# A change to a kernel

A Trainium2 kernel in raw Bass. Each change is traced through the code before it is run; then its result is given, and at the end why.

## The inputs

The reference program's inputs, by name, type and shape:

~~~text
L0_attn_x: float32 [16, 256, 128]
L0_attn_ln_g: float32 [128]
L0_attn_ln_b: float32 [128]
L0_attn_w_qkv: float32 [1024, 128]
L0_attn_w_out: float32 [128, 512]
L0_ffn_router_w: float32 [128, 8]
L0_ffn_router_b: float32 [8]
L0_ffn_sw1: float32 [128, 256]
L0_ffn_sb1: float32 [256]
L0_ffn_sw2: float32 [256, 128]
L0_ffn_sb2: float32 [128]
L0_ffn_rw1: float32 [8, 128, 256]
L0_ffn_rb1: float32 [8, 256]
L0_ffn_rw2: float32 [8, 256, 128]
L0_ffn_rb2: float32 [8, 128]
L1_attn_ln_w: float32 [128]
L1_attn_ln_b: float32 [128]
L1_attn_uv_w: float32 [640, 128]
L1_attn_uv_b: float32 [640]
L1_attn_gamma: float32 [2, 128]
L1_attn_beta: float32 [2, 128]
L1_attn_w: float32 [127]
L1_attn_o_w: float32 [128, 256]
L1_attn_o_b: float32 [128]
L1_ffn_gate_w: float32 [32, 128]
L1_ffn_gate_bias: float32 [32]
L1_ffn_expert_gate: float32 [32, 64, 128]
L1_ffn_expert_up: float32 [32, 64, 128]
L1_ffn_expert_down: float32 [32, 128, 64]
L1_ffn_shared_gate: float32 [128, 128]
L1_ffn_shared_up: float32 [128, 128]
L1_ffn_shared_down: float32 [128, 128]
~~~

## The kernel

This version passes the check below. Parts that the changes do not touch are left out, as marked.

~~~python
from contextlib import ExitStack
import numpy as np
import concourse.bass as bass
from concourse import mybir
F32 = mybir.dt.float32
F32R = mybir.dt.float32r
BF16 = mybir.dt.bfloat16
ALU = mybir.AluOpType
ACT = mybir.ActivationFunctionType
AX_X = mybir.AxisListType.X
P = 128
SEQS, SEQ, D = 16, 256, 128
G = 2
TOK = G * SEQ
TILES = TOK // P
STEPS = SEQS // G
LAST = STEPS - 1
HEADS, DH, WINDOW = 8, 64, 128
PAIRS = HEADS // 2
UNITS = PAIRS * G
# ... lines 21 to 25 left out
RING = 4
# ... lines 27 to 41 left out
    def at(self, s, i=None):
        done = s * self.per_step + (self.per_step if i is None else i + 1)
        return self.sem, done * self.unit
# ... lines 45 to 54 left out
        self.engine, self.met = engine, {}
    def wait_ge(self, sem, value):
        if value > self.met.get(sem, 0):
            self.met[sem] = value
            self.engine.wait_ge(sem, value)
def two_layers(nc, A, out):
    pe, act, dve, pool, sp = nc.tensor, nc.scalar, nc.vector, nc.gpsimd, nc.sync
    with ExitStack() as ctx:
        def sb(name, shape, dt=F32):
            return ctx.enter_context(nc.sbuf_tensor(name, shape, dt))
        def semaphore(name):
            return ctx.enter_context(nc.semaphore("s_" + name))
        def event(name, per_step=1, unit=1):
            return Event(semaphore(name), per_step, unit)
# ... lines 69 to 75 left out
        wide = sb("wide", [P, PAIRS, TOK])
        wqk_whole, wv_whole = wide[:, 0, :], wide[:, 1, :]
        uvw_whole = wide[:, 2:4, :].rearrange("p a t -> p (a t)")[:, 0:5 * P]
        for name, whole in (("wqk", wqk_whole), ("wv", wv_whole), ("uvw", uvw_whole)):
            weights[name] = (whole, A[name])
        rope0 = weight("rope0", [P, 4, SEQ])
# ... lines 82 to 84 left out
        wb = sb("wb", [P, 2 * RING, TOK])
# ... lines 86 to 93 left out
        rope1 = weight("rope1", [P, 2, SEQ])
# ... lines 95 to 97 left out
        relb = weight("relb", [P, 2, SEQ], bass.AP(tensor=A["wext"].tensor, offset=0,
                                                   ap=[[1, P], [P, 2], [1, SEQ]]))
# ... lines 100 to 121 left out
        lg0 = sb("lg0", [P, TILES, E0])
        mx0 = sb("mx0", [P, TILES])
        pr0 = sb("pr0", [P, TILES, E0])
        sm0 = sb("sm0", [P, TILES])
        top0 = sb("top0", [P, TILES, 8])
        mr0 = sb("mr0", [P, TILES, E0])
        wr0 = sb("wr0", [P, E0, TILES])
        wt0 = sb("wt0", [E0, TOK])
        qka = sb("qka", [P, 2, TOK])
        qks = sb("qks", [P, 2, TOK])
        rtmp = sb("rtmp", [P, 2, TOK])
        qr = sb("qr", [P, PAIRS, TOK])
        kr = sb("kr", [P, PAIRS, TOK])
        vr = sb("vr", [P, TILES, HEADS, DH])
        nmax = sb("nmax", [P, 3, 4])
        pw = sb("pw", [P, 2, 4, SEQ])
        pt = sb("pt", [P, 2, 8, P])
        den = sb("den", [P, 3, 4])
        rden = sb("rden", [P, TILES, HEADS])
        atc = sb("atc", [P, 4, TOK])
        hid = pw[:, :, :, :].rearrange("p r (a b) k -> p (r a) (b k)", b=2)
        z0r = y1r
        lay = pt[:, 1, 4:8, :].rearrange("p a q -> p (a q)")
        wden = pt[0:HEADS, 0, 4:8, :].rearrange("p a q -> p (a q)")
        acc0 = lay
        out0 = [[(y0r if s else x1s)[:, :, :].rearrange("p t d -> p (t d)"),
                 pt[:, 0, 4:8, :].rearrange("p a q -> p (a q)")] for s in range(STEPS)]
        def rows_of(ap):
            return ap.rearrange("p (t d) -> p t d", d=D)
        z1r = orow = rows_of(wide[:, 3, :])
        er1 = sb("er1", [P, TILES * E1])
        sc1 = sb("sc1", [P, TILES, E1])
        ch1 = sb("ch1", [P, TILES, E1])
        top = sb("top", [P, TILES * GROUPS, 8])
# ... lines 156 to 165 left out
        def half_pt(r):
            return pt[:, r, 0:4, :].rearrange("p a q -> p (a q)")
        ut = [[wide[:, 3, :], atc[:, 3, :]] if s else [half_pt(0), half_pt(1)] for s in range(STEPS)]
        kk = [(pw[:, 0, :, :] if s else qks[:, :, :].rearrange("p a (b k) -> p (a b) k", k=SEQ)).rearrange(
            "p (g j) k -> p g j k", g=G) for s in range(STEPS)]
        qa1, qs1 = qka, qks
        vrow = [rtmp[:, g, :].rearrange("p (b e) -> p b e", e=GE) for g in range(G)]
        gu = sb("gu", [P, 2, TOK])
        y1f = [pw[:, 1, 2:4, :].rearrange("p a k -> p (a k)") if s else gu[:, 0, :] for s in range(STEPS)]
        bs = gu[:, 1, :]
        sgl = wide[:, 0:3, :]
        hh = [atc[:, n, :] for n in range(3)] + [
            pt[:, n // 2, 4 * (n % 2):4 * (n % 2) + 4, :].rearrange("p a q -> p (a q)") for n in range(3)]
        ps = ctx.enter_context(nc.psum_tensor("ps", [P, 8, 512], F32))
        scratch0 = nc.dram_tensor("scratch0", (E0, TOK), F32).ap()
        scratch2 = nc.dram_tensor("scratch2", (HEADS, TOK), F32).ap()
        scratch1 = nc.dram_tensor("scratch1", (E1, TOK), F32).ap()
        def bank(k):
            return ps[:, k, :]
        SCORE_RING = (2, 3, 4, 5, 6)
        VALUE_BANK = 1
        TURN_BANKS = (0, 7)
        UPS0 = (4, 5)
        UPS1 = (0, 1, 4, 5)
        ACC = 7
        DOWNS0 = (0, 1)
        def score_bank(u, par):
            return SCORE_RING[(2 * u + par) % 5]
        def affine(s, i):
            return qa1[:, i, :] if s else bank((6, 2)[i])
        def columns0(s):
            return yc[0 if s == 0 else 1]
        def columns1(s):
            return yc[1 if s == LAST else 0]
        LOADED = {n: semaphore("w_" + n) for n in weights}
        X = [event("x_even", 1, 16), event("x_odd", 1, 16)]
        OUT = event("out", 1, 16)
        SCRATCH0, SCRATCH1, SCRATCH2 = (event(n, 1, 16) for n in ("scratch0", "scratch1", "scratch2"))
        DEN_WIDE = event("den_wide", 2, 16)
        WB = [semaphore(f"wb{k}") for k in range(RING)]
        STAGED = [semaphore(f"staged{k}") for k in range(2)]
        CONSTANTS, IDENT, SHORT_IDENT = event("constants"), event("ident"), event("short_ident")
        VARIANCE, RSTD = [event("variance0"), event("variance1")], [event("rstd0"), event("rstd1")]
        SHIFT = [event("shift0"), event("shift1")]
        Y0_ROWS, Z0_ROWS, Y1_ROWS, Z1_ROWS = (event(n) for n in ("y0_rows", "z0_rows", "y1_rows", "z1_rows"))
        Y0_TURNED, Z0_TURNED, Y1_TURNED, Z1_TURNED = (event(n) for n in (
            "y0_turned", "z0_turned", "y1_turned", "z1_turned"))
        Y0_HIGH, Y0_LOW, Y1_COLS, Y1_HIGH, Y1_LOW = (event(n) for n in (
            "y0_high", "y0_low", "y1_cols", "y1_high", "y1_low"))
        Z0_HIGH, Z0_COLS, Z0_LOW, Z1_HIGH, Z1_COLS, Z1_LOW = (event(n) for n in (
            "z0_high", "z0_cols", "z0_low", "z1_high", "z1_cols", "z1_low"))
        WQK_SPLIT, WV_SPLIT, UVW_SPLIT = event("wqk_split"), event("wv_split"), event("uvw_split")
# ... lines 218 to 225 stand in the diff
            "logits0", "logits0_rows", "logits0_less", "exp0", "weights0", "weights0_turned", "wt0"))
        UP0, GELU, DOWN0 = (event(n, 2 * (E0 + 1)) for n in ("up0", "gelu", "down0"))
        WEIGHTED0, ADDED0 = event("weighted0", E0), event("added0", E0 - 2)
        ATTENTION_OUT, JOINED0 = event("attention_out"), event("joined0")
        LAY0, ROWS0, X1, X1S = event("lay0"), event("rows0"), event("x1"), event("x1s")
        LOGITS1, TANH1, WEIGHTS1, WEIGHTS1_TURNED, WT1 = (
            event(n) for n in ("logits1", "tanh1", "weights1", "weights1_turned", "wt1"))
        UV, UV_SILU, AFFINE, SWAPPED1, TURNED1, ROPED1 = (event(n, k) for n, k in (
            ("uv", 3), ("uv_silu", 3), ("affine", 2), ("swapped1", 2), ("turned1", 2), ("roped1", 2)))
        V1, V1_BIASED, V1_SILU, QK1, KERNEL1, KV1, GATED = (event(n, 2) for n in (
            "v1", "v1_biased", "v1_silu", "qk1", "kernel1", "kv1", "gated"))
        GATE, SILU, UP, HH_WEIGHED, DOWN = (event(n, CH1 + 1) for n in (
            "gate", "silu", "up", "hh_weighed", "down"))
        HH_POOL, HH_DVE = event("hh_pool", CH1 - 2), event("hh_dve", 2)
        GATED_OUT, LAY1, ROWS1, OUT_ROWS = event("gated_out"), event("lay1"), event("rows1"), event("out_rows")
        HIGH, LOW = event("high"), event("low", 13)
# ... lines 242 to 244 left out
        def wb_layer1(n, s):
            return WB[n % RING], 16 * min(s + 2, STEPS) + 64 * s + 32 * (n // RING + 1)
# ... lines 247 to 252 left out
        def seqs(ap):
            return ap.rearrange("p (g t) -> p g t", g=G)
        def table(rope, i):
            return spread(rope[:, i, :], [(0, G), (1, SEQ)])
# ... lines 257 to 266 left out
            half = gu[:, n % 2, :].rearrange("p (c k) -> p c k", k=P)[:, 0:chunks, :]
            src = A["sgu"] if name == "sgu" else A[name][:, c:c + 4, :]
            parts = [sgu[:, part, :, :] if name == "sgu" else {"eg": eg, "eu": eu}[name][:, part, c:c + 4, :]
                     for part in range(2)]
            return half, src, parts
        def sp_program():
            w = Waits(sp)
            sp.dma_start(xin[:, 0, :, :], A["x"][0]).then_inc(*X[0].one)
            for n, name in enumerate(load_order):
                if n % 2 == 0:
                    load(sp, name)
            sp.dma_start(xin[:, 1, :, :], A["x"][1]).then_inc(*X[1].one)
            def stage(n):
                if n >= 2:
# ... lines 281 to 287 stand in the diff
                    w.wait_ge(*WT0.at(s))
                for k in range(RING):
                    w.wait_ge(*(wb_layer0(k, 0) if s == 1 else wb_layer1(RING + k, s - 2)) if s else (WB[k], 0))
                if s:
                    by_token = bass.AP(tensor=scratch0.tensor, offset=0, ap=[[1, P], [P, E0 * TILES]])
                    with nc.allow_non_contiguous_dma(reason="a weight of 4 bytes goes to each row"):
# ... lines 294 to 299 stand in the diff
                for k in range(RING):
                    if s == 1:
                        w.wait_ge(*WEIGHTED0.at(0, 2 * k + 1))
                    elif s:
                        w.wait_ge(*HH_WEIGHED.at(s - 2, 1 + 2 * (RING + k) + 1))
                    src = bass.AP(tensor=scratch0.tensor, offset=2 * k * TOK,
                                  ap=[[0, P], [TOK, 2], [1, TOK]])
                    sp.dma_start(wb[:, 2 * k:2 * k + 2, :], src).then_inc(WB[k], 16)
            def weights_layer1(s, n):
# ... lines 309 to 314 stand in the diff
                    w.wait_ge(*HH_WEIGHED.at(s, 1 + 2 * (n - RING) + 1))
                elif s < LAST:
                    w.wait_ge(*WEIGHTED0.at(s + 1, 2 * k + 1))
                else:
                    w.wait_ge(*HH_WEIGHED.at(s - 1, 1 + 2 * (RING + k) + 1))
                for par in range(2):
                    src = bass.AP(tensor=scratch1.tensor, offset=(4 * n + par) * TOK,
                                  ap=[[0, 64], [2 * TOK, 2], [1, TOK]])
                    sp.dma_start(wb[64 * par:64 * par + 64, 2 * k:2 * k + 2, :], src).then_inc(WB[k], 16)
            def denominators(s):
                w.wait_ge(*DEN_COPIED.at(s))
                w.wait_ge(*DEN_WIDE.at(s - 1))
                sp.dma_start(scratch2, wden).then_inc(*SCRATCH2.one)
                w.wait_ge(*SCRATCH2.at(s))
# ... lines 329 to 336 left out
                for par in range(2):
                    src = bass.AP(tensor=scratch2.tensor, offset=par * TOK,
                                  ap=[[0, 64], [2 * TOK, PAIRS], [1, TOK]])
                    sp.dma_start(wide[64 * par:64 * par + 64, :, :], src).then_inc(*DEN_WIDE.one)
            def output(s):
                w.wait_ge(*OUT_ROWS.at(s))
                sp.dma_start(out[s], orow[:, :, :]).then_inc(*OUT.one)
            for s in range(STEPS):
                if s == 0:
                    stage(0)
                    stage(1)
                    stage(2)
                    stage(3)
                    stage(4)
# ... lines 351 to 356 stand in the diff
                    stage(6)
                denominators(s)
                if s:
                    for n in range(RING):
                        weights_layer1(s - 1, n)
                if s + 2 < STEPS:
                    w.wait_ge(*X1.at(s))
                    sp.dma_start(xin[:, s % 2, :, :], A["x"][s + 2]).then_inc(*X[s % 2].one)
# ... lines 365 to 373 stand in the diff
            w = Waits(pe)
            freed = {}
            def take(k):
                if k in freed:
                    w.wait_ge(*freed[k])
            def turn_rows(src, k, done, emptied):
                take(k)
                for t in range(TILES):
                    m = pe.transpose(bank(k)[:, t * P:(t + 1) * P], src[:, t, :], ident[:, :])
                m.then_inc(*done.one)
                freed[k] = emptied
            def long_product(k, high, low, moving):
                pe.matmul(bank(k), high, moving[:, 0, :], start=True, stop=False)
                pe.matmul(bank(k), high, moving[:, 1, :], start=False, stop=False)
# ... lines 388 to 400 left out
            def project(s, p, k):
# ... lines 402 to 409 left out
                freed[k] = (ROPED if s else STRAIGHT).at(s, p)
            def values(s, t, k):
# ... lines 412 to 417 left out
                freed[k] = VALUE_ROWS.at(s, t)
            def scores(s, u):
                p, g = u // G, u % G
                banks = [score_bank(u, par) for par in range(2)]
# ... lines 422 to 428 left out
                for qt in range(2):
                    for par, b in enumerate(banks):
                        rows = slice(64 * par, 64 * par + 64)
                        q0 = g * SEQ + qt * P
                        m = pe.matmul(ps[:, b, qt * SEQ:(qt + 1) * SEQ], qr[rows, p, q0:q0 + P],
                                      kr[rows, p, g * SEQ:(g + 1) * SEQ], start=False, stop=True,
                                      skip_group_check=True)
                m.then_inc(*SCORES.one)
                for par, b in enumerate(banks):
                    freed[b] = EXPS.at(s, 2 * u + par)
            def turn(s, u, par):
                k = TURN_BANKS[par]
                w.wait_ge(*EXPS.at(s, 2 * u + par))
                take(k)
                for j in range(4):
                    kt, qt = j // 2, j % 2
                    m = pe.transpose(bank(k)[:, j * P:(j + 1) * P],
# ... lines 446 to 463 stand in the diff
                for t in range(TILES):
                    m = pe.transpose(bank(k)[0:HEADS, t * P:(t + 1) * P], rden[:, t, :], ident[:, :])
                m.then_inc(*DEN_TURNED.one)
                freed[k] = DEN_COPIED.at(s)
            def logits0(s, k):
                w.wait_ge(*Y0_LOW.at(s))
                w.wait_ge(*LOW.at(0, SPLIT_RW0))
                take(k)
                for t in range(TILES):
                    c, rows = 2 * E0 * t, slice(t * P, (t + 1) * P)
                    pe.matmul(bank(k)[:, c:c + 2 * E0], columns0(s)[:, 0, rows],
                              rw0[:, :, :].rearrange("p a e -> p (a e)"), start=True, stop=False,
                              skip_group_check=True)
                    m = pe.matmul(bank(k)[:, c:c + E0], columns0(s)[:, 1, rows], rw0[:, 0, :],
                                  start=False, stop=True, skip_group_check=True)
                m.then_inc(*LOGITS0.one)
                freed[k] = LOGITS0_ROWS.at(s)
            def turn_weights0(s, k):
# ... lines 482 to 486 left out
                freed[k] = WT0.at(s)
# ... lines 488 to 490 left out
            def up0_half(s, e, c):
# ... lines 492 to 498 left out
                freed[k] = GELU.at(s, n)
            def down0(s, e):
# ... lines 501 to 509 left out
                freed[k] = JOINED0.at(s) if e == E0 else WEIGHTED0.at(s, e)
            def attention_out(s):
                w.wait_ge(LOADED["wo0"], 16)
                w.wait_ge(*NORMALISED.at(s))
                for c in range(4):
                    m = pe.matmul(bank(ACC), wo0[:, c, :], atc[:, c, :], start=False, stop=c == 3)
                m.then_inc(*ATTENTION_OUT.one)
            def rows0(s, k):
# ... lines 518 to 522 left out
                freed[k] = X1.at(s)
            def rows1(s, k):
# ... lines 525 to 529 left out
                freed[k] = OUT_ROWS.at(s)
            def logits1(s, k):
# ... lines 532 to 538 left out
                freed[k] = TANH1.at(s)
            def turn_weights1(s, k):
# ... lines 541 to 545 left out
                freed[k] = WT1.at(s)
            def uv(s, c, i, k):
# ... lines 548 to 554 left out
                freed[k] = UV_SILU.at(s, i)
            def v1(s, h, k):
# ... lines 557 to 564 left out
                freed[k] = V1_BIASED.at(s, h)
            def qk1(s, g, k):
                w.wait_ge(*ROPED1.at(s, 1))
                take(k)
                for jb in range(2):
                    j0 = g * SEQ + jb * P
                    m = pe.matmul(bank(k)[:, jb * SEQ:(jb + 1) * SEQ], qa1[:, 1, j0:j0 + P],
                                  qa1[:, 0, g * SEQ:(g + 1) * SEQ], start=True, stop=True)
                m.then_inc(*QK1.one)
                freed[k] = KERNEL1.at(s, g)
            def kv1(s, g, k):
# ... lines 576 to 578 left out
                for ec in range(2):
                    for jb in range(2):
                        m = pe.matmul(bank(k)[:, ec * SEQ:(ec + 1) * SEQ],
# ... lines 582 to 584 left out
                freed[k] = GATED.at(s, g)
            def up1(s, c):
# ... lines 587 to 593 left out
                freed[bg] = SILU.at(s, c + 1)
                take(bu)
                long_product(bu, *upw, columns1(s)).then_inc(*UP.one)
                freed[bu] = HH_WEIGHED.at(s, c + 1)
            def down1(s, c):
# ... lines 599 to 602 left out
                    take(ACC)
                pe.matmul(bank(ACC), sd[:, :] if c < 0 else ed[:, c, :], hh[(c + 1) % len(hh)], start=c < 0,
                          stop=c == CH1 - 1).then_inc(*DOWN.one)
                freed[ACC] = LAY1.at(s)
            def gated_out(s):
                w.wait_ge(LOADED["wo1"], 16)
                w.wait_ge(*GATED.at(s, 1))
                for ec in range(2):
                    m = pe.matmul(bank(ACC), wo1[:, ec, :], gu[:, ec, :], start=False, stop=False)
                m.then_inc(*GATED_OUT.one)
            def attention(s):
                first, second = s == 0, s == 1
                if first:
                    scores(s, 0)
# ... lines 617 to 627 stand in the diff
                    if u == 0 and s > 1:
# ... lines 629 to 636 stand in the diff
                        turn_weights0(s, score_bank(5, 1))
                    if u == 4 and second:
                        turn_z1(0, score_bank(4, 1))
                    if u == 5 and second:
                        uv(0, 2, 0, 3)
                    if u == 6 and second:
                        uv(0, 0, 1, 4)
                        v1(0, 0, 5)
                    if u == 6 and not second:
                        up0_half(s, E0, 0)
                    if u == 7 and not second:
                        up0_half(s, E0, 1)
                if second:
                    uv(0, 1, 2, 0)
# ... lines 651 to 657 stand in the diff
                    up0_half(s, 0, 0)
                up0_half(s, 0, 1)
            def experts0(s):
                x, n, more = s - 1, s + 1, s < LAST
                down0(s, E0)
                up0(s, 1)
                if more:
                    turn_z0(n, 3)
                down0(s, 0)
                up0(s, 2)
                if more:
                    project(n, 0, 2)
                down0(s, 1)
                up0(s, 3)
# ... lines 672 to 700 left out
                if s == 0:
                    scores(n, 0)
                down0(s, 7)
                if s == 0:
                    scores(n, 1)
# ... lines 706 to 740 left out
            def experts1(s):
                x, n, more = s - 1, s + 1, s < LAST
# ... lines 743 to 788 left out
                if more:
                    scores(n, 0)
# ... lines 791 to 794 left out
                if more:
                    scores(n, 1)
# ... lines 797 to 817 left out
            up1(LAST, -1)
            up1(LAST, 0)
            down1(LAST, -1)
            up1(LAST, 1)
            gated_out(LAST)
            up1(LAST, 2)
            for c in range(CH1):
                down1(LAST, c)
                if c + 3 < CH1:
                    up1(LAST, c + 3)
            rows1(LAST, 4)
        def act_program():
# ... lines 830 to 833 left out
            def copy(dst, src, done):
                act.activation(dst, src, ACT.Copy).then_inc(*done.one)
# ... lines 836 to 840 left out
            def y0_high(s, k):
                w.wait_ge(*Y0_TURNED.at(s))
                copy(columns0(s)[:, 0, :], bank(k), Y0_HIGH)
            def y1_cols(s, k):
# ... lines 845 to 847 left out
                copy(y1f[s], bank(k), Y1_COLS)
            def y1_high(s):
                w.wait_ge(*Y1_COLS.at(s))
                if s < LAST:
                    w.wait_ge(*UP.at(s - 1))
                copy(columns1(s)[:, 0, :], y1f[s], Y1_HIGH)
# ... lines 854 to 859 left out
            def value_rows(s, t, k):
                w.wait_ge(*VALUES.at(s, t))
                w.wait_ge(*WEIGHED.at(s - 1))
                copy(vr[:, t, :, 0:DH], bank(k).rearrange("p (h d) -> p h d", d=DH), VALUE_ROWS)
            def exps(s, u, par):
                w.wait_ge(*MAXIMA.at(s, u))
                w.wait_ge(*(INVERTED.at(s, u - 3) if u >= 3 else INVERTED.at(s - 1)))
                if u >= 2:
                    w.wait_ge(*TRANSPOSED.at(s, 2 * (u - 2) + par))
                elif s == 1:
                    w.wait_ge(*DOWN0.at(0))
                for qt in range(2):
                    j = 2 * par + qt
                    m = act.activation(
# ... lines 874 to 885 stand in the diff
            def exp0(s):
                w.wait_ge(*LOGITS0_LESS.at(s))
                act.activation(pr0[:, :, :], lg0[:, :, :], ACT.Exp).then_inc(*EXP0.one)
            def wt0_copy(s, k):
                w.wait_ge(*WEIGHTS0_TURNED.at(s))
                copy(wt0[:, :], bank(k)[0:E0, :], WT0)
            def gelu(s, e):
                for c in range(2):
                    gelu_half(s, e, c)
            def gelu_half(s, e, c):
                n = 2 * place0(e) + c
                w.wait_ge(*UP0.at(s, n))
                if n < 4:
                    w.wait_ge(*TRANSPOSED.at(s, 2 * 6 + n))
# ... lines 900 to 922 left out
            def y1_rows(s):
                normalise(1, 0, s, y1r, x1, Y1_ROWS)
            def z1_rows(s):
                w.wait_ge(*NORMALISED.at(s))
                normalise(1, 1, s, z1r, x1, Z1_ROWS)
            def tanh1(s, k):
                w.wait_ge(*LOGITS1.at(s))
                act.activation(er1[:, :], bank(k)[:, 0:TILES * E1], ACT.Tanh, scale=0.5).then_inc(*TANH1.one)
            def wt1_copy(s, k):
                w.wait_ge(*WEIGHTS1_TURNED.at(s))
                w.wait_ge(*SCRATCH1.at(s - 1))
                copy(wt1[:, :], bank(k)[0:E1, :], WT1)
            def uv_silu(s, c, i, dst, k):
                w.wait_ge(*UV.at(s, i))
# ... lines 937 to 943 stand in the diff
                w.wait_ge(*UV_SILU.at(s, 0))
                w.wait_ge(*QK1.at(s - 1))
                if s == 0:
                    w.wait_ge(*V1_BIASED.at(0))
                for i in range(2):
                    act.activation(affine(s, i), bs[:, :], ACT.Identity, bias=cols[:, C_BETA + i:C_BETA + i + 1],
                                   scale=cols[:, C_GAMMA + i:C_GAMMA + i + 1]).then_inc(*AFFINE.one)
            def v1_silu(s, h):
                w.wait_ge(*V1_BIASED.at(s, h))
                act.activation(vrow[h][:, :, :], vrow[h][:, :, :], ACT.Silu).then_inc(*V1_SILU.one)
            def silu(s, c):
                w.wait_ge(*GATE.at(s, c + 1))
                if c >= 2:
                    w.wait_ge(*hh_event(s, c - 3))
                else:
                    if s < LAST:
                        w.wait_ge(*NORMALISED.at(s + 1))
                    if s:
                        w.wait_ge(*hh_event(s - 1, (14, 15, 13)[c + 1]))
                act.activation(sgl[:, (c + 1) % 3, :], bank(UPS1[2 * ((c + 1) % 2)]), ACT.Silu).then_inc(*SILU.one)
            def attention(s):
                first, second = s == 0, s == 1
                if first or second:
                    exps(s, 0, 0)
# ... lines 968 to 976 stand in the diff
                    if u == 6 and first:
                        wt0_copy(s, score_bank(5, 1))
# ... lines 979 to 1005 stand in the diff
                    affine1(0)
            def experts0(s):
                x, n, more = s - 1, s + 1, s < LAST
                if more:
                    z0_rows(n)
                gelu(s, 1)
                if more:
                    z0_cols(n, 3)
                gelu(s, 2)
                gelu(s, 3)
                if s > 1:
                    wt1_copy(x, 6)
                gelu(s, 4)
                gelu(s, 5)
# ... lines 1020 to 1052 left out
            def experts1(s):
                x, n, more = s - 1, s + 1, s < LAST
# ... lines 1055 to 1073 left out
                uv_silu(s, 1, 2, ut[s][1], 3)
                silu(x, 7)
                tanh1(s, 2)
                silu(x, 8)
                v1_silu(s, 0)
                silu(x, 9)
                v1_silu(s, 1)
                if not more:
                    y1_high(s)
                for c in range(10, 15):
                    silu(x, c)
                if not more:
                    wt1_copy(s, 6)
                silu(x, 15)
# ... lines 1088 to 1093 stand in the diff
            act.activation(short_ident[:, :], ident[:, :], ACT.Identity).then_inc(*SHORT_IDENT.one)
            z0_rows(0)
            y0_rows(0)
            z0_cols(0, 6)
            y0_high(0, 7)
            for t, k in enumerate((4, 5, 4, 5)):
                value_rows(0, t, k)
            for s in range(STEPS):
                attention(s)
                if s == 1:
                    experts0_and_chain1(s)
                else:
                    experts0(s)
                if s:
                    experts1(s)
            for c in range(-1, CH1):
                silu(LAST, c)
            lay1(LAST)
        def dve_program():
# ... lines 1113 to 1171 left out
                    w.wait_ge(*TURNED_K.at(s, p))
                    dve.tensor_tensor(kr[:, p, :], kr[:, p, :], rtmp[:, h, :], ALU.add).then_inc(*ROPED_K.one)
                w.wait_ge(*TURNED_Q.at(s, p))
                dve.tensor_tensor(qr[:, p, :], bank(k) if s else qka[:, h, :], qr[:, p, :],
                                  ALU.add).then_inc(*ROPED.one)
            def maxima(s, u):
                first, second = score_bank(u, 0), score_bank(u, 1)
                w.wait_ge(*SCORES.at(s, u))
                w.wait_ge(*(EXPS.at(s, 2 * (u - 3) + 1) if u >= 3 else EXPS.at(s - 1)))
                parts = [(first, 0, 2)] if second == first + 1 else [(first, 0, 1), (second, 1, 1)]
                for b, i, n in parts:
                    m = dve.tensor_reduce(
                        nmax[:, u % 3, 2 * i:2 * i + 2 * n],
                        ps[:, b:b + n, :].rearrange("p b (q k) -> p (b q) k", k=SEQ), AX_X, ALU.max, negate=True)
# ... lines 1186 to 1193 stand in the diff
                                bank(TURN_BANKS[par])).then_inc(*PT.one)
            def invert(s, u):
                p, g = u // G, u % G
                w.wait_ge(*EXPS.at(s, 2 * u + 1))
                if u == 0:
                    w.wait_ge(*DEN_TURNED.at(s - 1))
                dve.reciprocal(rden[:, 2 * g:2 * g + 2, 2 * p:2 * p + 2].rearrange("p q h -> p h q"),
                               den[:, u % 3, :].rearrange("p (h q) -> p h q", q=2)).then_inc(*INVERTED.one)
            def rank(gt, eq, rk, value, n):
                other = spread(value, [(n, TILES), (0, n), (1, n)])
                self_ = spread(value, [(n, TILES), (1, n), (0, n)])
                dve.tensor_tensor(gt[:, :, :, :], other, self_, ALU.is_gt)
                own(dve.tensor_tensor(eq[:, :, :, :], other, self_, ALU.is_equal))
                own(dve.tensor_tensor(eq[:, :, :, :], eq[:, :, :, :],
                                      spread(tri[:, :, :], [(0, TILES), (E0, n), (1, n)]), ALU.mult))
                own(dve.tensor_tensor(gt[:, :, :, :], gt[:, :, :, :], eq[:, :, :, :], ALU.add))
                own(dve.tensor_reduce(rk[:, :], gt[:, :, :, :].rearrange("p t e f -> p (t e) f"),
# ... lines 1211 to 1230 left out
            def route0_weights(s):
                w.wait_ge(*EXP0.at(s))
                w.wait_ge(*SCRATCH0.at(s - 1))
                own(dve.tensor_reduce(sm0[:, :], pr0[:, :, :], AX_X, ALU.add))
                own(dve.reciprocal(mx0[:, :], sm0[:, :]))
                own(dve.tensor_tensor(pr0[:, :, :], pr0[:, :, :], spread(mx0[:, :], [(1, TILES), (0, E0)]),
                                      ALU.mult))
                dve.scalar_tensor_tensor(
                    out=wr0[:, :, :].rearrange("p e t -> p t e"), in0=mr0[:, :, :], scalar=TAKEN, in1=pr0[:, :, :],
                    op0=ALU.is_equal, op1=ALU.mult).then_inc(*WEIGHTS0.one)
            def weigh0(s, e):
# ... lines 1242 to 1244 left out
                if e == 0:
                    w.wait_ge(*WEIGHED.at(s))
# ... lines 1247 to 1270 left out
            def out_rows(s, k):
# ... lines 1272 to 1274 left out
                w.wait_ge(*GATED.at(min(s + 1, LAST)))
# ... lines 1276 to 1318 left out
            def v1_bias(s, h, k):
                w.wait_ge(LOADED["vb"], 16)
                w.wait_ge(*V1.at(s, h))
                w.wait_ge(*ROPED_K.at(min(s + 1, LAST)))
# ... lines 1323 to 1330 left out
            flipped = bass.AP(tensor=r.tensor, offset=r.offset + SEQ - 1,
                              ap=[list(r.ap[0]), [SEQ, 2], [-1, SEQ]])
            def kernel1(s, g, k):
                w.wait_ge(LOADED["relb"], 16)
                w.wait_ge(*QK1.at(s, g))
                own(dve.scalar_tensor_tensor(
                    out=kk[s][:, g, :, :], in0=bank(k).rearrange("p (j i) -> p j i", i=SEQ),
# ... lines 1338 to 1341 left out
            def gate1(s, g, k):
# ... lines 1343 to 1347 left out
                for ec in range(2):
                    m = dve.tensor_tensor(
                        gu[:, ec, g * SEQ:(g + 1) * SEQ], bank(k)[:, ec * SEQ:(ec + 1) * SEQ],
                        ut[s][ec][:, g * SEQ:(g + 1) * SEQ], ALU.mult)
                m.then_inc(*GATED.one)
            def weighted(s, c):
# ... lines 1354 to 1362 left out
                w.wait_ge(*wb_layer1(c // 2, s))
                dve.tensor_tensor(hh[h], bank(k), wb[:, c % (2 * RING), :], ALU.mult).then_inc(*HH_WEIGHED.one)
# ... lines 1365 to 1370 left out
            def attention(s):
                first, second = s == 0, s == 1
                if first:
                    maxima(s, 0)
                    maxima(s, 1)
                    route0_logits(0, 6)
                    rope_out(s, 1, 3)
                    rope_in(s, 3, 1)
                for u in range(UNITS):
                    pt_copy(s, u, 0)
                    pt_copy(s, u, 1)
                    if u < UNITS - 2:
                        maxima(s, u + 2)
                    if u == 0 and s > 1:
                        out_rows(s - 2, 1)
                    invert(s, u)
                    if u == 0 and second:
                        x1_rows(0, score_bank(0, 1))
# ... lines 1389 to 1395 stand in the diff
                    if u == 2 and first:
                        route0_less(s)
                    if u == 4 and first:
                        route0_weights(s)
                    if u == 5 and first:
                        variance0(1)
                    if u == 4 and second:
                        z1_low(0, score_bank(4, 1))
                    if u == 6 and second:
                        v1_bias(0, 0, 5)
                if second:
                    v1_bias(0, 1, 2)
                    variance0(2)
                if first:
                    shifts(0, 1)
            def experts0(s):
                x, n, first, more = s - 1, s + 1, s == 0, s < LAST
# ... lines 1413 to 1436 left out
                if first:
# ... lines 1438 to 1440 left out
                if first:
# ... lines 1442 to 1445 left out
                if first:
                    maxima(n, 0)
                weigh0(s, 7)
                lay0(s)
                if first:
                    maxima(n, 1)
# ... lines 1452 to 1487 left out
            def experts1(s):
                x, n, more = s - 1, s + 1, s < LAST
# ... lines 1490 to 1526 left out
                    route0_less(n)
                else:
                    route1_mask(s)
                weighted(x, 12)
                gate1(s, 0, 3)
                gate1(s, 1, 6)
                if not more:
                    route1_top(s)
                weighted(x, 13)
                if not more:
                    route1_weights(s)
                weighted(x, 14)
                if more:
                    maxima(n, 0)
                weighted(x, 15)
# ... lines 1542 to 1547 stand in the diff
            split_wqk()
            z0_low(0, 6)
            rope_in(0, 0, 2)
            rope_in(0, 1, 3)
            y0_low(0, 7)
            rope_out(0, 0, 2)
            dve.wait_ge(LOADED["rw0"], 16)
            split_high(rw0[:, 0, :], rw0_whole[:, :])
            rope_in(0, 2, 0)
            for s in range(STEPS):
                attention(s)
                if s == 1:
                    experts0_and_chain1(s)
                else:
# ... lines 1562 to 1564 left out
            out_rows(LAST - 1, 1)
            for c in range(-1, CH1):
                weighted(LAST, c)
            out_rows(LAST, 4)
        def pool_program():
# ... lines 1570 to 1588 left out
            def rope_turn(s, p):
# ... lines 1590 to 1592 left out
                w.wait_ge(*SCORES.at(s - 1))
# ... lines 1594 to 1597 left out
            def normalise(s, p):
                w.wait_ge(*DEN_WIDE.at(s))
                w.wait_ge(*OUT_COLS.at(s))
                pool.tensor_tensor(atc[:, p, :], atc[:, p, :], wide[:, p, :], ALU.mult).then_inc(*NORMALISED.one)
# ... lines 1602 to 1673 left out
            def experts0(s):
                n, more = s + 1, s < LAST
# ... lines 1676 to 1732 left out
            def experts1(s):
# ... lines 1734 to 1746 left out
                if s < LAST:
# ... lines 1748 to 1763 left out
            shortcut(LAST)
            for c in range(CH1 - 2):
                gate_hidden(LAST, c)
# ... lines 1767 to 1771 left out
def shape_constants():
# ... lines 1773 to 1776 left out
    tok = np.arange(SEQ, dtype=np.float64)
    rope0 = np.zeros((P, 4, SEQ), f4)
# ... lines 1779 to 1790 left out
    rope1 = np.zeros((P, 2, SEQ), f4)
# ... lines 1792 to 1840 left out
def kernel(**inputs):
# ... lines 1842 to 1851 left out
    return got.reshape(STEPS, P, TILES, D).transpose(0, 2, 1, 3).reshape(SEQS, SEQ, D)
~~~

## The check

Each version is built for the chip and then run in the instruction-level simulator with its race detector on. The run must end, and the outputs must be finite and agree with the reference within bounds. A version can fail by a data race, a semaphore race, a deadlock, NaN or inf, wrong values, a read of memory that it has not written, or a refusal by the build. The simulator fills memory that was never written with NaN and refuses most reads of bytes that still belong to an earlier tile.

## Change 1, to the kernel above

~~~diff
--- before.py
+++ after.py
@@ -218,8 +218,8 @@
         PROJECTED, SWAPPED, STRAIGHT, TURNED_K, TURNED_Q, ROPED_K, ROPED = (event(n, PAIRS) for n in (
             "projected", "swapped", "straight", "turned_k", "turned_q", "roped_k", "roped"))
         VALUES, VALUE_ROWS = event("values", TILES), event("value_rows", TILES)
-        SCORES, MAXIMA, INVERTED, WEIGHED, OUT_COLS = (event(n, UNITS) for n in (
-            "scores", "maxima", "inverted", "weighed", "out_cols"))
+        SCORES, MAXIMA, INVERTED = (event(n, UNITS) for n in ("scores", "maxima", "inverted"))
+        WEIGHED, OUT_COLS = event("weighed", PAIRS), event("out_cols", PAIRS)
         EXPS, TRANSPOSED, PT = (event(n, 2 * UNITS) for n in ("exps", "transposed", "pt"))
         DEN_TURNED, DEN_COPIED, NORMALISED = event("den_turned"), event("den_copied"), event("normalised", PAIRS)
         LOGITS0, LOGITS0_ROWS, LOGITS0_LESS, EXP0, WEIGHTS0, WEIGHTS0_TURNED, WT0 = (event(n) for n in (
@@ -281,7 +281,7 @@
                     w.wait_ge(*LOW.at(0, SPLIT_STAGED + n - 2))
                 half, src, _ = staging(n)
                 sp.dma_start(half, src).then_inc(STAGED[n % 2], 16)
-            def weights_layer0(s):
+            def weights_layer0_out(s):
                 if s:
                     w.wait_ge(*WEIGHTS0.at(s))
                 else:
@@ -294,6 +294,7 @@
                         sp.dma_start(by_token, wr0[:, :, :].rearrange("p e t -> p (e t)")).then_inc(*SCRATCH0.one)
                 else:
                     sp.dma_start(scratch0, wt0[:, :]).then_inc(*SCRATCH0.one)
+            def weights_layer0(s):
                 w.wait_ge(*SCRATCH0.at(s))
                 if s == 0:
                     w.wait_ge(*LOW.at(0, SPLIT_W1 + 2))
@@ -309,6 +310,9 @@
                 k = n % RING
                 if n == 0:
                     w.wait_ge(*WT1.at(s))
+                    if s == LAST:
+                        for k in range(RING):
+                            w.wait_ge(*wb_layer1(RING + k, s - 1))
                     sp.dma_start(scratch1, wt1[:, :]).then_inc(*SCRATCH1.one)
                 w.wait_ge(*SCRATCH1.at(s))
                 if n >= RING:
@@ -351,6 +355,9 @@
                 if s == 1:
                     stage(7)
                     stage(8)
+                weights_layer0_out(s)
+                if s > 1:
+                    output(s - 2)
                 weights_layer0(s)
                 if s == 0:
                     stage(5)
@@ -365,9 +372,9 @@
                 if s:
                     for n in range(RING, 2 * RING):
                         weights_layer1(s - 1, n)
-                    output(s - 1)
             for n in range(2 * RING):
                 weights_layer1(LAST, n)
+            output(LAST - 1)
             output(LAST)
             sp.wait_ge(*OUT.at(LAST))
         def pe_program():
@@ -446,18 +453,21 @@
                                      pw[:, u % 2, 2 * par + qt, kt * P:(kt + 1) * P], ident[:, :])
                 m.then_inc(*TRANSPOSED.one)
                 freed[k] = PT.at(s, 2 * u + par)
-            def weigh(s, u):
-                p, g, b = u // G, u % G, VALUE_BANK
-                w.wait_ge(*PT.at(s, 2 * u + 1))
-                w.wait_ge(*VALUE_ROWS.at(s, 2 * g + 1))
+            def weigh(s, p):
+                b = VALUE_BANK
+                w.wait_ge(*PT.at(s, 2 * (G * p + G - 1) + 1))
+                w.wait_ge(*VALUE_ROWS.at(s))
                 take(b)
-                for kt in range(2):
-                    for par in range(2):
-                        m = pe.matmul(bank(b)[64 * par:64 * par + 64, 0:SEQ], vr[:, 2 * g + kt, 2 * p + par, :],
-                                      pt[:, u % 2, 4 * par + 2 * kt:4 * par + 2 * kt + 2, :].rearrange(
-                                          "p q k -> p (q k)"), start=kt == 0, stop=kt == 1)
+                for g in range(G):
+                    u = G * p + g
+                    for kt in range(2):
+                        for par in range(2):
+                            m = pe.matmul(bank(b)[64 * par:64 * par + 64, g * SEQ:(g + 1) * SEQ],
+                                          vr[:, 2 * g + kt, 2 * p + par, :],
+                                          pt[:, u % 2, 4 * par + 2 * kt:4 * par + 2 * kt + 2, :].rearrange(
+                                              "p q k -> p (q k)"), start=kt == 0, stop=kt == 1)
                 m.then_inc(*WEIGHED.one)
-                freed[b] = OUT_COLS.at(s, u)
+                freed[b] = OUT_COLS.at(s, p)
             def turn_denominators(s, k):
                 w.wait_ge(*INVERTED.at(s))
                 take(k)
@@ -617,11 +627,9 @@
                     logits0(0, 6)
                     scores(s, 1)
                 for u in range(UNITS):
-                    if u and (second or s > 1 and u > 2):
-                        weigh(s, u - 1)
+                    if u and u % G == 0:
+                        weigh(s, u // G - 1)
                     turn(s, u, 0)
-                    if u and first or u == 2 and s > 1:
-                        weigh(s, u - 1)
                     if u == 0 and s > 1:
                         scores(s, 2)
                     turn(s, u, 1)
@@ -629,8 +637,6 @@
                         rows1(s - 2, 1)
                     if 0 < u < UNITS - 2 or u == 0 and s < 2:
                         scores(s, u + 2)
-                    if u == 1 and s > 1:
-                        weigh(s, 0)
                     if u == 0 and second:
                         rows0(0, score_bank(0, 1))
                     if u == 5 and first:
@@ -651,7 +657,7 @@
                     v1(0, 1, 2)
                 else:
                     up0_half(s, 0, 0)
-                weigh(s, 7)
+                weigh(s, PAIRS - 1)
                 turn_denominators(s, 6)
                 if second:
                     up0(s, E0)
@@ -874,12 +880,11 @@
                         pw[:, u % 2, j, :], ps[:, score_bank(u, par), qt * SEQ:(qt + 1) * SEQ], ACT.Exp,
                         bias=nmax[:, u % 3, j:j + 1], scale=1.0, accum_out=den[:, u % 3, j:j + 1])
                 m.then_inc(*EXPS.one)
-            def out_cols(s, u):
-                p, g = u // G, u % G
-                w.wait_ge(*WEIGHED.at(s, u))
-                if u == UNITS - G and s > 1:
+            def out_cols(s, p):
+                w.wait_ge(*WEIGHED.at(s, p))
+                if p == PAIRS - 1 and s > 1:
                     w.wait_ge(*GATED.at(s - 1))
-                copy(atc[:, p, g * SEQ:(g + 1) * SEQ], bank(VALUE_BANK)[:, 0:SEQ], OUT_COLS)
+                copy(atc[:, p, :], bank(VALUE_BANK), OUT_COLS)
             def denominators(s, k):
                 w.wait_ge(*DEN_TURNED.at(s))
                 copy(wden, bank(k)[0:HEADS, :], DEN_COPIED)
@@ -937,7 +942,7 @@
                 if s == 0 and c == 2:
                     w.wait_ge(*LOW.at(0, SPLIT_STAGED + len(staged) - 1))
                 elif s == 0:
-                    w.wait_ge(*WEIGHED.at(1, 6 + c))
+                    w.wait_ge(*WEIGHED.at(1))
                 act.activation(dst, bank(k), ACT.Silu, bias=cols[:, C_UVB + c:C_UVB + c + 1],
                                scale=1.0).then_inc(*UV_SILU.one)
             def affine1(s):
@@ -968,9 +973,9 @@
                     exps(s, 0, 1)
                 for u in range(1, UNITS):
                     exps(s, u, 0)
-                    if u > 2 or u == 2 and s < 2:
-                        out_cols(s, u - 2)
-                    if u == 1 and not first:
+                    if u > 1 and u % G == 1:
+                        out_cols(s, u // G - 1)
+                    if u == 1 and second:
                         exp0(s)
                     if u == 4 and first:
                         exp0(s)
@@ -979,27 +984,23 @@
                     if u == 5 and second:
                         z1_cols(0, score_bank(4, 1))
                     exps(s, u, 1)
-                    if u == 2 and s > 1:
-                        out_cols(s, 0)
                     if u == 3 and second:
                         z1_rows(0)
                 if second:
                     uv_silu(0, 2, 0, bs[:, :], 3)
-                    out_cols(s, 6)
+                    v1_silu(0, 0)
+                    v1_silu(0, 1)
                     uv_silu(0, 0, 1, ut[0][0], 4)
-                    v1_silu(0, 0)
-                    out_cols(s, 7)
+                    out_cols(s, PAIRS - 1)
                     denominators(s, 6)
                     uv_silu(0, 1, 2, ut[0][1], 0)
-                    v1_silu(0, 1)
                     gelu(s, E0)
                     gelu_half(s, 0, 0)
                 else:
                     gelu_half(s, E0, 0)
-                    out_cols(s, 6)
                     gelu_half(s, E0, 1)
                     gelu_half(s, 0, 0)
-                    out_cols(s, 7)
+                    out_cols(s, PAIRS - 1)
                     denominators(s, 6)
                 gelu_half(s, 0, 1)
                 if second:
@@ -1088,6 +1089,7 @@
                 if more:
                     y1_high(s)
                     exps(n, 0, 0)
+                    exp0(n)
                     exps(n, 0, 1)
                 lay1(x)
             w.wait_ge(*IDENT.at(0))
@@ -1186,8 +1188,8 @@
                 m.then_inc(*MAXIMA.one)
             def pt_copy(s, u, par):
                 w.wait_ge(*TRANSPOSED.at(s, 2 * u + par))
-                if u >= 2:
-                    w.wait_ge(*WEIGHED.at(s, u - 2))
+                if u >= G:
+                    w.wait_ge(*WEIGHED.at(s, u // G - 1))
                 elif s == 1:
                     w.wait_ge(*LAY0.at(0))
                 dve.tensor_copy(pt[:, u % 2, 4 * par:4 * par + 4, :].rearrange("p a q -> p (a q)"),
@@ -1389,7 +1391,7 @@
                         variance1(0)
                     if u == 2 and second:
                         shifts(1, 0)
-                    if u == 1 and not first:
+                    if u == 1 and second:
                         route0_weights(s)
                     if u == 1 and first:
                         route0_top(s)
@@ -1542,6 +1544,7 @@
                 y1_low(s)
                 if more:
                     maxima(n, 1)
+                    route0_weights(n)
             dve.wait_ge(*CONSTANTS.at(0))
             variance0(0)
             shifts(0, 0)
~~~

### Trace

1. The diff, in order.
 - WEIGHED and OUT_COLS go from 8 to 4 increments per step.
 - SP: `weights_layer0` is split into `weights_layer0_out` (wr0 or wt0 to scratch0) and the rest.
 - SP: `weights_layer1` gains a loop of waits on WB before the scratch1 write at `s == LAST`.
 - SP: `output(s - 2)` sits between the two halves; `output(LAST - 1)` moves behind the last `weights_layer1` loop.
 - PE: `weigh(s, p)` does a pair into bank 1, columns 0:512; its call sites change.
 - ACT: `out_cols(s, p)` copies 512 columns to atc; `uv_silu` waits `WEIGHED.at(1)`; `v1_silu` and `exp0` move.
 - DVE: `pt_copy` waits on the pair; `route0_weights` moves into `experts1`.

2. Counts. `at(s, i)` gives s*4 + i + 1, and `at(s)` gives 4(s+1). Printed users: `value_rows` and `weigh0` use the whole step, and so does `normalise` for OUT_COLS, so they follow the new count. `pt_copy` for u=2 or 3 waits `WEIGHED.at(s, 0)`, and for u=7 `at(s, 2)`. pt slot u%2 equals g, so slots 0 and 1 hold the units of one pair; u=2 overwrites unit 0 only after pair 0 was weighed. That holds.

3. PE `weigh`. Do two starts in one bank spoil a sum? Rows 64*par take separate quadrants. For g=0: kt=0 starts, kt=1 accumulates, both halves. Then g=1 starts and clears the bits of the bank in those quadrants. The Trainium skill's PSUM page says that only bits are cleared and data stays, and g=0 is complete by then. The width is 2*256 = 512 fp32, one bank. The outer wait is `PT.at(s, 2*(2p+1)+1)`: 3, 7, 11, 15. The suspicion closes.

4. Circular waits in attention. PE at u=2 calls `weigh(s, 0)`, needing PT index 3, which DVE produces in its u=1 trip. ACT copies pair 0 at u=3, between `exps(s,3,0)` and `exps(s,3,1)`. PE at u=4 takes bank 1 by `OUT_COLS.at(s, 0)`, after that copy. The last: `weigh(s, 3)` needs `OUT_COLS.at(s, 2)`, copied at ACT's u=7. For s > 1, `rows1(s-2, 1)` leaves bank 1 to OUT_ROWS, made by DVE at u=0. No cycle shows here.

5. Step 1 on ACT. `uv_silu(0, 0, 1, ut[0][0], 4)` writes pt[:,0,0:4], read by pair 3; `WEIGHED.at(1)` covers both slots. PE reaches `weigh(1, 3)` after `uv(0,1,2,0)` and `v1(0,1,2)`; bank 0 comes free by PT and bank 2 by EXPS of unit 7. `v1_silu(0, 1)` needs `V1_BIASED.at(0, 1)`, which DVE does after its loop, on PE's `v1(0,1,2)`. The interiors of `v1` and `v1_bias` are partly left out; no printed wait turns back to ACT's later `uv_silu`.

6. `exp0(n)` and `route0_weights(n)`. Trips s=1..6 of `experts1` serve n=2..7; s=1 keeps its place under `second`, s=0 under `first`. `LOGITS0_LESS.at(n)` comes from `route0_less(n)` earlier in DVE's `experts1`. The wr0 rewrite waits `SCRATCH0.at(n-1)`, the end of the previous DMA out of wr0. The call that fills mr0 for n > 1 stands in left-out lines.

7. SP outputs. Iterations s=2..7 send outputs 0..5, then 6 and 7 follow. `OUT_ROWS.at(s-2)` is made in DVE's attention(s) at u=0, before what `weights_layer0(s)` serves. Count 8 in all, so `OUT.at(LAST)` = 128 is reachable as far as this order goes.

8. The added loop in `weights_layer1`:
`k = n % RING` / `if n == 0:` / `if s == LAST:` / `for k in range(RING):` / `w.wait_ge(*wb_layer1(RING + k, s - 1))`.
The waits themselves: `wb_layer1(4+k, 6)` = 16*8 + 384 + 64 = 576. Each WB[k] has by then 8 layer-0 loads of 16 (128) and seven layer-1 steps of 64 (448): 576. They can be met. But does k keep its value? It is the same local name: after the loop k is 3, while n is 0.

9. Follow n=0 at s=7 with k=3. The else arm waits `HH_WEIGHED.at(6, 1 + 2*7 + 1)`, index 16, a later count than intended but reachable. Then the two DMAs take offset 0 and TOK of scratch1 (n=0 rows) and write `wb[64 * par:..., 6:8, :]`, incrementing WB[3], not WB[0]. Slot 0 gets nothing.

10. n=1 and n=2 go to slots 1 and 2 with k recomputed. Then n=3: k=3, wait `HH_WEIGHED.at(6, 16)`, already met, so the memo in `Waits` issues nothing. It writes `wb[64 * par:..., 6:8, :]` and increments WB[3] as well. Is the n=0 write finished? Between the two SP waits only on SCRATCH1 and HH_WEIGHED of step 6; neither is caused by the n=0 load. The Trainium skill's DMA page says two DMAs through the same engine are not ordered; only the completion semaphore orders them. So two writes of the same bytes stand unordered, with different data. Slots 6:8 race, for both values of par.

11. What follows. DVE's `weighted(7, 0)` waits `wb_layer1(0, 7)` = 128 + 448 + 32 = 608 on WB[0], which stands at 576. SP's n=4 waits `HH_WEIGHED.at(7, 2)`, index of c=1, which DVE can reach only after c=0. WB[0] never moves, so DVE and SP block each other. The wait on WB[3] that either load could meet, at c=6, is never reached, so no semaphore race is shown by it.

12. Weighing. Two faults follow from the shadowed k: an unordered write pair on wb[:, 6:8, :], and a hang of DVE and SP. Both are certain on every schedule. The race is met first: SP issues n=3 directly behind n=0..2 without any further block, while the hang is only known once all other work has run dry, n=4 coming after n=3. The remaining doubt is whether the detector treats the two loads as ordered by their shared queue; the explicit WB waits before the scratch0 and scratch1 rewrites on that same queue speak against that. The forecast is a data race, with the hang as the second choice.

Verdict before the run: it fails with a data race (chance of passing: 3 in 100).

### Result

The version failed with a data race.

~~~text
RaceCondition: Single-core race (core 0)
WRITE(wb) without proper synchronization with prior op WRITE(wb) that updates s_wb3 to 592, but this WRITE only waited on s_wb3 >= 576. Both are SDMA packets (numbered per (queue, engine) ring, over the whole run, in the order their producers registered them): prior is packets on HWDGE queue of SP (qSPDynamicHW) engines 0,1,2,3,4,5,6,7,8,9,10,11,12,13,14,15 (#217 on engine 0); current is packets on HWDGE queue of SP (qSPDynamicHW) engines 0,1,2,3,4,5,6,7,8,9,10,11,12,13,14,15 (#223 on engine 0): same ring (engine 0), but no packet from #217 up to (not including) #223 carries DMB or WB, and a b [cut]
Prior Instruction I-483 :  SP DMACopy wait:S[s_hh_weighed]>=119 out=[dt.float32@wb_set+3072:[[4096, 64], [512, 2], [1, 512]]] in=[dt.float32@scratch1_set:[[0, 64], [1024, 2], [1, 512]]] queue=qSPDynamicHW mode=Copy oob_is_err=True cce_op=AluOpType.bypass single_packet=False ant_dge_precooked=False  update:S[s_wb3]+=16
Current Instruction I-489 :  SP DMACopy out=[dt.float32@wb_set+3072:[[4096, 64], [512, 2], [1, 512]]] in=[dt.float32@scratch1_set+6144:[[0, 64], [1024, 2], [1, 512]]] queue=qSPDynamicHW mode=Copy oob_is_err=True cce_op=AluOpType.bypass single_packet=False ant_dge_precooked=False  update:S[s_wb3]+=16
~~~

## Trying a fix

Steps 8 to 10 found it. The prior WRITE, I-483, is the n=0, par=0 load: source offset 0, wait 119, s_wb3 to 592. The current WRITE, I-489, is n=3, source +6144, same wb+3072, after only 576. The added loop needs its own variable.

~~~diff
--- before.py
+++ after.py
@@ -312,6 +312,6 @@
                     w.wait_ge(*WT1.at(s))
                     if s == LAST:
-                        for k in range(RING):
-                            w.wait_ge(*wb_layer1(RING + k, s - 1))
+                        for slot in range(RING):
+                            w.wait_ge(*wb_layer1(RING + slot, s - 1))
                     sp.dma_start(scratch1, wt1[:, :]).then_inc(*SCRATCH1.one)
                 w.wait_ge(*SCRATCH1.at(s))
~~~

With `slot` as the loop variable, k stays 0 for n=0, so the load fills wb[:, 0:2, :] and raises WB[0] to 608, the count DVE waits for at c=0. The four waits at 576 still guard the scratch1 rewrite. No count or space changes. What remains is the tail of step 7, with `output(LAST - 1)` moved behind its loads and left-out waits in `out_rows`; likely these hold. Chance of passing: 90 in 100.

The patched version passed the check.

The pass confirms that the loop variable was the fault, and the patched version was not run on a chip. The patch cures it: n = 0 to 3 fill four different slots again, with all four waits of the loop kept. It adds no order and gives up no part of the change. The left-out waits in `out_rows` were a guess, which the passing run does not contradict. Whether the four waits are needed was not tested.

## Why change 1 failed

The deciding rule, from the Trainium skill's DMA page, is that a write after an earlier write is not ordered by a shared queue or ring; the issuing engine has to know the first DMA complete before it issues the second, as by a wait on its semaphore or through an engine that made that wait.

Before the change k stayed `n % RING`, so the loads n = 0 to 3 had four different slots, and each load from n = 4 on waited for the weighing that freed its slot.

A chip would be harmed as step 11 says (not run there).

The trace in hindsight. The forecast was right, by the right cause: step 8 asked whether k keeps its value, and steps 9 and 10 followed it to the pair.

Step 10 is false in "Between the two SP waits only on SCRATCH1 and HH_WEIGHED". No wait stands between them: the n = 0 load already waited for 6 × 17 + 17 = 119, and the memo drops the later counts, none of which is higher. The finding is unaffected.

The result settles step 12's doubt: the detector does not take the shared ring as an order between these two writes. The hang of step 11 was not seen, since the race ended the run first; the patched version runs to its end without it. Step 5 left the interiors of `v1` and `v1_bias`, and step 6 the call that fills mr0, to left-out lines.

To carry over. When a change adds a loop inside a function, check whether its loop variable already names something used further down, and follow that value into each slot index and semaphore; then check that a second DMA into the same bytes of a slot is issued only after its engine knows the first complete, as by a wait on its semaphore or through an engine that made that wait.
